# A change to a kernel

A Trainium2 kernel in raw Bass. Each change is traced through the code before it is run; then its result is given, and at the end why.

## The inputs

From the reference program:

~~~python
kernel_name = 'mk_perceiver_d1_seqx_r4_47a45c'
~~~

The reference program's inputs, by name, type and shape:

~~~text
x: float32 [16, 64, 256]
ctx_1024: float32 [16, 256, 256]
L0_xattn_Wq: float32 [256, 256]
L0_xattn_bq: float32 [256]
L0_xattn_Wk: float32 [256, 256]
L0_xattn_bk: float32 [256]
L0_xattn_Wv: float32 [256, 256]
L0_xattn_bv: float32 [256]
L0_xattn_Wo: float32 [256, 256]
L0_xattn_bo: float32 [256]
L0_attn_W_qkv: float32 [768, 256]
L0_attn_b_qkv: float32 [768]
L0_attn_W_lat: float32 [16, 16]
L0_attn_b_lat: float32 [16]
L0_attn_W_proj: float32 [256, 256]
L0_attn_b_proj: float32 [256]
L0_ffn_router_w: float32 [256, 8]
L0_ffn_router_b: float32 [8]
L0_ffn_expert_up: float32 [8, 1024, 256]
L0_ffn_expert_down: float32 [8, 256, 1024]
~~~

## The kernel

This version passes the check below. Parts that the changes do not touch are left out, as marked.

~~~python
from contextlib import ExitStack
import numpy as np
import concourse.bass as bass
from concourse import mybir
F32 = mybir.dt.float32
BF16 = mybir.dt.bfloat16
U32 = mybir.dt.uint32
ALU = mybir.AluOpType
ACT = mybir.ActivationFunctionType
AX_X = mybir.AxisListType.X
P = 128
B, L, D = 16, 64, 256
LC = 256
H = 16
HD = D // H
T = B * L // P
BT = P // L
KC = D // P
G = 4
NJ = KC * G
E, DFF = 8, 1024
FC = DFF // P
EPS = 1e-5
SCALE = HD ** -0.5
MASKED = -1e30
EVALS = 5
ND = 5
ROWS = {0: 8, T - 1: 7}
COMMON = 5
def thirds(a, b):
    n = b - a
    ends = [a, a + (n + 2) // 3, a + (n + 2) // 3 + (n + 1) // 3, b]
    return list(zip(ends, ends[1:]))
def dve_rows(t):
    return thirds(0, ROWS.get(t, COMMON))
def act_rows(t):
    return [(5, 8), (8, 12), (12, 16)] if ROWS.get(t, COMMON) == 5 else thirds(ROWS[t], BT * NJ)
MAX_BLOCKS = 2 * B * L // P + E - 1
NEWTON = 24
OFF_BY = 1e-3
C3 = 2.0
ORDER = {
    "PE": """
        B:warm_turn2 C:turn2 F:v1+ B:flag C:attend2 B:again0 F:stats B:tau B:weights0 F:norm B:again1 B:weights1 F:queries B:attend
        C:proj B:out F:keys B:norm2 C:router B:qkv F:scores0 F:scores1 B:latent B:warm_windows B:windows F:scores2 F:warm_scores3 C:logits F:scores3
        F:v0""",
    "ACT": """
        C:turn2 F:stats C:attend2 M:sums00 M:sums01 B:weights0 M:sums02 F:norm M:sums10 B:weights1 M:sums11 M:sums12
        B:attend M:sums20 M:sums21 M:sums22 B:norm2 F:keys M:sums30 C:router B:qkv F:scores0 B:latent F:scores1
        M:sums31 M:sums32 F:scores2 F:scores3 B:exp2 M:sums40 M:sums41 M:sums42""",
    "DVE": """
        B:tau F:stats M:sums00 F:norm B:weights0 M:sums01 M:sums02 M:update0 B:weights1 F:queries M:sums10 M:sums11
        M:sums12 M:update1 M:sums20 C:proj B:out M:sums21 B:norm2 C:norm3 M:sums22 M:update2 B:qkv M:sums30 M:sums31
        M:sums32 B:latent F:start0 B:windows M:update3 C:logits M:sums40 B:sum2 F:start1 M:sums41 M:sums42 F:v0
        M:update4 M:general F:v1""",
    "POOL": """
        F:stats C:proj B:out C:router C:logits F:xb F:start0 B:windows B:sum2 F:start1""",
}
ORDER = {engine: [tuple(x.split(":")) for x in text.split()] for engine, text in ORDER.items()}
LAG = {"F": 0, "M": 1, "B": 2, "C": 3}
DRAIN = {
    "PE": """
        C:turn2:5 F:v1:7 C:attend2:5 B:flag:6 B:again0:6 B:tau:6 B:weights0:6 R:rank:0 B:again1:6 B:weights1:6 C:proj:5
        B:attend:6 B:out:6 C:router:5 B:norm2:6 B:qkv:6 E:turn:0 C:logits:5 B:latent:6 E:turn:1 E:up0:0 E:up1:0
        B:windows:6 E:up2:0 E:up3:0 B:flag:7 E:down0:0 E:down1:0 E:down2:0 E:turn:2 B:again0:7 B:tau:7 E:down3:0
        B:weights0:7 E:up0:1 E:up1:1 C:turn2:6 E:up2:1 B:again1:7 E:up3:1 B:weights1:7 E:down0:1 C:attend2:6
        B:attend:7 C:proj:6 B:out:7 E:down1:1 E:down2:1 E:down3:1 B:norm2:7 C:router:6 E:up0:2 B:qkv:7 E:up1:2
        C:logits:6 B:latent:7 E:up2:2 E:up3:2 B:windows:7 E:down0:2 E:down1:2 E:down2:2 E:turn:3 E:down3:2 E:up0:3
        E:up1:3 E:up2:3 E:up3:3 E:down0:3 E:down1:3 C:turn2:7 R:rank:1 E:down2:3 E:down3:3 E:turn:4 C:attend2:7
        E:up0:4 E:up1:4 E:up2:4 E:up3:4 C:proj:7 E:down0:4 E:down1:4 E:turn:5 E:down2:4 E:down3:4 E:turn:6 E:up0:5
        C:router:7 E:up1:5 C:logits:7 E:up2:5 E:up3:5 E:down0:5 E:down1:5 E:up0:6 E:up1:6 R:rank:2 E:down2:5 E:down3:5
        E:up2:6 E:up3:6 E:down0:6 E:down1:6 E:turn:7 E:down2:6 E:up0:7 E:down3:6 E:up1:7 E:up2:7 E:up3:7 E:down0:7
        E:down1:7 E:down2:7 E:down3:7""",
    "ACT": """
        C:turn2:5 C:attend2:5 M:sums00:7 M:sums01:7 R:exp:0 B:weights0:6 M:sums02:7 M:sums10:7 M:sums11:7 M:sums12:7
        B:weights1:6 M:sums20:7 M:sums21:7 M:sums22:7 B:attend:6 M:sums30:7 M:sums31:7 M:sums32:7 B:norm2:6 C:router:5
        M:sums40:7 B:qkv:6 M:sums41:7 M:sums42:7 B:latent:6 E:gelu0:0 E:gelu1:0 B:exp2:6 B:weights0:7 C:turn2:6
        E:gelu0:1 E:gelu1:1 B:weights1:7 E:load:2 C:attend2:6 B:attend:7 B:norm2:7 C:router:6 E:load:3 B:qkv:7
        B:latent:7 E:load:4 E:load:5 E:gelu0:2 E:gelu1:2 R:exp:1 B:exp2:7 E:gelu0:3 E:load:6 E:gelu1:3 C:turn2:7
        C:attend2:7 E:gelu0:4 E:gelu1:4 C:router:7 E:load:7 E:gelu0:5 R:exp:2 E:gelu1:5 E:gelu0:6 E:gelu1:6 E:gelu0:7
        E:gelu1:7""",
    "DVE": """
        M:sums00:7 B:tau:6 R:greatest:0 M:sums01:7 M:sums02:7 R:choose:0 M:update0:7 B:weights0:6 M:sums10:7 R:place:0
        M:sums11:7 M:sums12:7 M:update1:7 B:weights1:6 C:proj:5 M:sums20:7 M:sums21:7 M:sums22:7 M:update2:7
        M:sums30:7 M:sums31:7 B:out:6 C:norm3:5 M:sums32:7 B:norm2:6 M:update3:7 M:sums40:7 B:qkv:6 E:tokens:0
        M:sums41:7 M:sums42:7 E:turned:0 B:latent:6 E:turned:1 C:logits:5 M:update4:7 M:general:7 B:windows:6 B:tau:7
        B:sum2:6 E:gate:0 E:turned:2 B:weights0:7 B:weights1:7 C:proj:6 B:out:7 C:norm3:6 B:norm2:7 E:gate:1 B:qkv:7
        C:logits:6 R:greatest:1 B:latent:7 B:windows:7 E:turned:3 E:gate:2 B:sum2:7 R:choose:1 R:place:1 E:turned:4
        E:gate:3 C:proj:7 E:turned:5 C:norm3:7 E:gate:4 E:turned:6 C:logits:7 R:greatest:2 R:choose:2 R:place:2
        E:gate:5 E:turned:7 E:gate:6 R:blocks:2 E:gate:7""",
    "POOL": """
        R:send0:0 R:send1:0 R:send2:0 R:send3:0 R:send4:0 C:proj:5 B:out:6 C:router:5 B:windows:6 B:sum2:6 E:add:0
        C:proj:6 B:out:7 C:router:6 E:add:1 B:windows:7 B:sum2:7 E:add:2 E:add:3 C:proj:7 R:send0:1 R:send1:1 E:add:4
        C:router:7 R:send0:2 E:add:5 E:add:6 E:add:7""",
}
BANKS = {
    "norm": {"xnT": 0}, "queries": {"q": 1}, "keys": {"k0": 2, "k1": 3}, "v0": {"v0": 2}, "v1": {"v1": 1},
    "scores0": {"s0": 0, "s1": 1}, "scores1": {"s2": 2, "s3": 3}, "scores2": {"s4": 0, "s5": 1},
    "scores3": {"s6": 2, "s7": 3}, "weights0": {"t0": 4, "t1": 5, "t2": 6, "t3": 7},
    "weights1": {"t4": 4, "t5": 5, "t6": 6, "t7": 7}, "attend": {"av": 4}, "out": {"wo": 5},
    "norm2": {"x2T": 6}, "qkv": {"qk": 7, "v": 4}, "latent": {"kl": 5, "vl": 6},
    "windows": {"l0": 7, "l1": 4, "l2": 5, "l3": 6}, "turn2": {"u0": 4, "u1": 5, "u2": 6, "u3": 7},
    "attend2": {"av2": 6}, "proj": {"pr": 6}, "router": {"x3T": 5}, "logits": {"rt": 4},
    "flag": {"fl": 3}, "tau": {"uT": 3},
    "rank": {"rk": 1}, "turn": {"et": 1}, "up0": {"eh0": 0}, "up2": {"eh1": 1}, "down0": {"ed": 2},
}
def lag(stage, step):
    return LAG[stage] + step.count("+")
def plan(engine):
    whole = [(stage, step.strip("+"), p - lag(stage, step)) for p in range(T) for stage, step in ORDER[engine] if p >= lag(stage, step)]
    return whole + [(stage, step, int(t)) for stage, step, t in (x.split(":") for x in DRAIN[engine].split())]
PLAN = {engine: plan(engine) for engine in ORDER}
FILLS = {bank: [(name, t) for _, step, t in PLAN["PE"] for name, at in BANKS.get(step, {}).items() if at == bank] for bank in range(8)}
WHERE = {fill: (bank, k) for bank, fills in FILLS.items() for k, fill in enumerate(fills)}
BANK = {name: at for step in BANKS.values() for name, at in step.items()}
def fills_till(name, t):
    return WHERE[name, t][1] + 1
WARM = {"warm_scores3": ("s7", 1), "warm_turn2": ("fl", 3), "warm_windows": ("l0", 1)}
STARTS = 4
LEVELS = [4] + [7] * (EVALS - 2) + [5]
READY = [2] + [5] * (EVALS - 1)
def level(it, k):
    return sum(LEVELS[:it]) + k + 1
PER = {"update_step": sum(LEVELS), "start_step": 2 * STARTS, "stats": 2,
       "sum_act": 3 * EVALS, "sum_dve": 3 * EVALS, "off_step": 3}
ZEROED = 5
PARTS = [(0, 5), (5, T - 1), (T - 1, T)]
EARLY = 8
CAP = T + 1
ROW = D + 1 + E
KEPT_LAG = 5
A0, A1, A2 = -0.0272, 1.527, 1.368
G0, G1 = 0.00693, 0.4176
def program(nc, a, out):
    with ExitStack() as ctx:
        def sb(name, shape, dt=F32):
            return ctx.enter_context(nc.sbuf_tensor(name, shape, dt))
        sems = {}
        def sem(name):
            if name not in sems:
                sems[name] = ctx.enter_context(nc.semaphore(name))
            return sems[name]
        def due(name, t, k=1):
            return sem(name), PER.get(name, 1) * t + k
        bank = [ctx.enter_context(nc.psum_tensor(f"bank{i}", [P, 512], F32)) for i in range(8)]
        def ps(name):
            return bank[BANK[name]]
        def full(name, t):
            return sem(f"bank{BANK[name]}_full"), fills_till(name, t)
        def filled(name):
            return sem(f"bank{BANK[name]}_full"), 1
        def emptied(name):
            return sem(f"bank{BANK[name]}_free"), 1
        def read_out(name, t):
            return sem(f"bank{BANK[name]}_free"), fills_till(name, t)
        def wait_free(pe, name, t):
            before = fills_till(name, t) - 1
            if before:
                pe.wait_ge(sem(f"bank{BANK[name]}_free"), before)
# ... lines 160 to 177 left out
        ident = sb("ident", [P, P])
# ... lines 179 to 212 left out
        flag = sb("flag", [P, 1], U32)
# ... lines 214 to 234 left out
        logits = sb("logits", [P, T, E])
# ... lines 236 to 263 left out
        lists = nc.dram_tensor("lists", (E * CAP * P, ROW), F32).ap()
# ... lines 265 to 270 left out
        def w_d(name):
            return a[name].rearrange("(c p) n -> p c n", p=P)
# ... lines 273 to 282 left out
        def whole(x):
            return x[tuple(slice(None) for _ in x.shape)]
        def sp_front(sp, n, i):
            t = 2 * n + i
            if not (isinstance(n, int) and n == 0):
                sp.wait_ge(*due("xb", t - 2))
                sp.wait_ge(*due("xn1", t - 2))
                sp.wait_ge(*full("k1", t - 2))
                sp.wait_ge(*full("v0", t - 2))
                sp.wait_ge(*full("v1", t - 2))
            sp.dma_start(xin[i][:, :], x_d[bass.ds(t, 1), :, :].rearrange("t p d -> p (t d)")).then_inc(sem(f"x_in{i}"), 16)
            sp.dma_start(ctxT[i][:, :, :], c_d[:, :, bass.ds(t * (BT * LC), BT * LC)]).then_inc(sem(f"ctx_in{i}"), 16)
        def sp_keep(sp, t):
            sp.wait_ge(*read_out("pr", t))
            sp.dma_start(out_d[t, :, :], x2[:, :]).then_inc(sem("x_kept"), 16)
        def ln_stats(dve, n, x, t):
            dve.bn_stats(out=ln[n]["st"][:, :], in_=x).then_inc(sem(f"ln{n}_stats"), 1)
            dve.wait_ge(*due(f"ln{n}_stats", t))
            parted(dve)
            dve.bn_aggr(out=ln[n]["mv"][:, :], in_=ln[n]["st"][:, :]).then_inc(sem(f"ln{n}_mean"), 1)
        def ln_rstd(pool, n, t):
            pool.wait_ge(*due(f"ln{n}_mean", t))
            parted(pool)
            pool.tensor_scalar(ln[n]["ve"][:, :], ln[n]["mv"][:, 1:2], EPS, 1.0, ALU.add, ALU.mult).then_inc(sem(f"ln{n}_var"), 1)
            pool.wait_ge(*due(f"ln{n}_var", t))
            pool.tensor_tensor(ln[n]["rstd"][:, :], ln[n]["ve"][:, :], nhalf[:, :], op=ALU.pow).then_inc(sem(f"ln{n}_rstd"), 1)
        def ln_apply(dve, n, y, x, t, done):
            dve.wait_ge(*due(f"ln{n}_rstd", t))
            dve.tensor_scalar(y, x, ln[n]["mv"][:, 0:1], ln[n]["rstd"][:, :], ALU.subtract, ALU.mult).then_inc(sem(done), 1)
        def after_first(t):
            return not (isinstance(t, int) and t == 0)
        mm = nc.tensor.matmul
        def transposed(dst, src):
            for c in range(KC):
                last = nc.tensor.transpose(dst[:, c * P:(c + 1) * P], src[:, c * P:(c + 1) * P], ident[:, :])
            return last
        def times(dst, xT, w, width=D):
            for c in range(KC):
                last = mm(dst[:, 0:width], xT[:, c, :], w[:, c, :], start=(c == 0), stop=(c == KC - 1))
            return last
        def parted(eng):
            eng.sem_inc(sem(f"parted_{eng.engine.name}"), 1)
        def pe_front(pe, step, t, n, i):
            if step == "norm":
                if t == 0:
                    pe.wait_ge(sem("w_ident"), 16)
                pe.wait_ge(*due("xn1", t))
                wait_free(pe, "xnT", t)
                transposed(ps("xnT"), xn1).then_inc(*filled("xnT"))
            if step == "queries":
                if t == 0:
                    pe.wait_ge(sem("w_q"), 16)
                pe.wait_ge(*read_out("xnT", t))
                wait_free(pe, "q", t)
                for c in range(KC):
# ... lines 338 to 377 left out
        def pe_back(pe, step, t, i):
            if step == "flag":
                pe.wait_ge(*due("off_step", t, 3))
                wait_free(pe, "fl", t)
                mm(ps("fl")[:, 0:1], ones[:, :], far[:, :], start=True, stop=True).then_inc(*filled("fl"))
            if step in ("again0", "again1"):
                b = int(step[-1])
# ... lines 385 to 392 left out
            if step == "tau":
                pe.wait_ge(*due("tau", t))
                wait_free(pe, "uT", t)
                nc.tensor.transpose(ps("uT")[:, 0:P], u_out[:, :, :].rearrange("p g n -> p (g n)"), ident[:, :]).then_inc(*filled("uT"))
            if step in ("weights0", "weights1"):
# ... lines 398 to 402 left out
                for c in range(KC):
                    for g in range(G):
# ... lines 405 to 407 left out
                        if c == KC - 1:
                            last.then_inc(*filled(f"t{b * G + g}"))
            if step == "attend":
                for m in range(G, 2 * G):
                    pe.wait_ge(*read_out(f"t{m}", t))
# ... lines 413 to 423 left out
            if step == "out":
                pe.wait_ge(*read_out("av", t))
                wait_free(pe, "wo", t)
                times(ps("wo"), oT, wo).then_inc(*filled("wo"))
            if step == "norm2":
                pe.wait_ge(*due("xn2", t))
                wait_free(pe, "x2T", t)
                transposed(ps("x2T"), xn2).then_inc(*filled("x2T"))
            if step == "qkv":
                pe.wait_ge(*read_out("x2T", t))
                for f, first, count in (("qk", 0, 2 * KC), ("v", 2 * KC, KC)):
# ... lines 435 to 439 left out
                    last.then_inc(*filled(f))
            if step == "latent":
                pe.wait_ge(*read_out("qk", t))
                wait_free(pe, "kl", t)
# ... lines 444 to 451 left out
                last.then_inc(*filled("vl"))
            if step == "windows":
                pe.wait_ge(*read_out("qk", t))
                pe.wait_ge(*read_out("kl", t))
                for g in range(G):
                    wait_free(pe, f"l{g}", t)
                for m in range(BT * KC):
                    b, c = divmod(m, KC)
                    for g in range(G):
                        last = mm(ps(f"l{g}")[:, m * L:(m + 1) * L],
                                  q2[32 * g:32 * g + 32, c, b, :, :].rearrange("p h q -> p (h q)"),
                                  klT[32 * g:32 * g + 32, c, b * L:(b + 1) * L], start=True, stop=True)
                        if m == BT * KC - 1:
                            last.then_inc(*filled(f"l{g}"))
            if step == "turn2":
                pe.wait_ge(*due("weights2", t))
                parted(pe)
                for g in range(G):
                    wait_free(pe, f"u{g}", t)
                    parted(pe)
                    for n in range(BT * KC):
                        last = nc.tensor.transpose(ps(f"u{g}")[0:L, n * P:(n + 1) * P], a2[:, g, n, :], ident[:, :])
                    last.then_inc(*filled(f"u{g}"))
            if step == "attend2":
                pe.wait_ge(*read_out("vl", t))
                parted(pe)
                for g in range(G):
                    pe.wait_ge(*read_out(f"u{g}", t))
                parted(pe)
                wait_free(pe, "av2", t)
                parted(pe)
                for b in range(BT):
                    for c in range(KC):
                        for g in range(G):
                            for par in range(2):
                                last = mm(ps("av2")[32 * g:32 * g + 32, c * P + b * L:c * P + (b + 1) * L],
                                          vz2[:, b, par, c * P + 32 * g:c * P + 32 * g + 32],
                                          a2T[:, g, b * KC + c, par * L:(par + 1) * L],
                                          start=(par == 0), stop=(par == 1))
                last.then_inc(*filled("av2"))
            if step == "proj":
                pe.wait_ge(*read_out("av2", t))
                wait_free(pe, "pr", t)
                times(ps("pr"), o2T, wproj).then_inc(*filled("pr"))
            if step == "router":
                pe.wait_ge(*due("xn3", t))
                wait_free(pe, "x3T", t)
                transposed(ps("x3T"), xn3).then_inc(*filled("x3T"))
            if step == "logits":
                pe.wait_ge(*read_out("x3T", t))
                wait_free(pe, "rt", t)
                times(ps("rt"), xn3T, wr, E).then_inc(*filled("rt"))
        def flat(x):
            return x.rearrange("p a b -> p (a b)")
        def flat3(x):
            return x.rearrange("p a b c -> p (a b c)")
        def act_front(act, step, t, n, i):
            if step == "norm":
                act.wait_ge(*full("xnT", t))
                if after_first(t):
                    act.wait_ge(*full("q", t - 1))
                act.activation(flat(xn1T[:, :, :]), ps("xnT")[:, 0:D], ACT.Copy).then_inc(*emptied("xnT"))
            if step == "keys":
                if t == 0:
                    act.wait_ge(sem("w_bq"), 32)
                for c in range(KC):
                    act.wait_ge(*full(f"k{c}", t))
                    if c == 0 and not (isinstance(n, int) and n == 0):
                        act.wait_ge(*full("t7", t - 2))
                    act.activation(kT[i][:, c, :], ps(f"k{c}")[:, :], ACT.Identity, bias=bqk[:, KC + c:KC + c + 1]).then_inc(*emptied(f"k{c}"))
# ... lines 522 to 526 left out
        def act_back(act, step, t, i):
            if step in ("weights0", "weights1"):
                for m in range(G * int(step[-1]), G * int(step[-1]) + G, 2):
                    act.wait_ge(*full(f"t{m}", t))
                    if m == 0 and after_first(t):
                        act.wait_ge(*full("av", t - 1))
                    act.activation(flat3(aT[:, m, :, :, :]), ps(f"t{m}")[:, :], ACT.Relu).then_inc(*emptied(f"t{m}"))
            if step == "attend":
                act.wait_ge(*full("av", t))
                if after_first(t):
                    act.wait_ge(*full("wo", t - 1))
                act.activation(flat(oT[:, :, :]), ps("av")[:, 0:D], ACT.Copy).then_inc(*emptied("av"))
            if step == "norm2":
                act.wait_ge(*full("x2T", t))
                if after_first(t):
                    act.wait_ge(*full("v", t - 1))
                act.activation(flat(xn2T[:, :, :]), ps("x2T")[:, 0:D], ACT.Copy).then_inc(*emptied("x2T"))
            if step == "qkv":
                act.wait_ge(*full("v", t))
                if after_first(t):
                    act.wait_ge(*full("vl", t - 1))
                for c in range(KC):
                    last = act.activation(v2T[:, c, :], ps("v")[:, c * P:(c + 1) * P], ACT.Identity,
                                          bias=bqkv[:, 2 * KC + c:2 * KC + c + 1])
                last.then_inc(*emptied("v"))
            if step == "latent":
                act.wait_ge(*full("kl", t))
                if after_first(t):
                    for g in range(G):
                        act.wait_ge(*full(f"l{g}", t - 1))
# ... lines 557 to 560 left out
            if step == "turn2":
                for g in range(G):
                    act.wait_ge(*full(f"u{g}", t))
                    if g == 0 and after_first(t):
                        act.wait_ge(*full("av2", t - 1))
                    act.activation(flat(a2T[:, g, :, :]), ps(f"u{g}")[0:L, :], ACT.Copy).then_inc(*emptied(f"u{g}"))
            if step == "attend2":
                act.wait_ge(*full("av2", t))
                if after_first(t):
                    act.wait_ge(*full("pr", t - 1))
                act.activation(flat(o2T[:, :, :]), ps("av2")[:, 0:D], ACT.Copy).then_inc(*emptied("av2"))
            if step == "router":
                act.wait_ge(*full("x3T", t))
                if after_first(t):
                    act.wait_ge(*full("rt", t - 1))
                act.activation(flat(xn3T[:, :, :]), ps("x3T")[:, 0:D], ACT.Copy).then_inc(*emptied("x3T"))
        def act_evals(act, it, half, t, i):
            if it == 0:
# ... lines 579 to 590 left out
        def masked_bias(dve, dst, bias, name):
            for par in range(2):
                last = dve.tensor_scalar(dst[:, par, :].rearrange("p (c b) -> p c b", c=KC), bias.unsqueeze(2).to_broadcast([P, KC, BT]), parity[:, par:par + 1], 1.0, ALU.mult, ALU.mult)
            last.then_inc(sem(name), 1)
            dve.wait_ge(sem(name), 1)
        def masked_queries(dve, dst, name, bias):
            for par in range(2):
                last = dve.scalar_tensor_tensor(out=dst[:, :, :, par, :].rearrange("p c b q -> p (c b) q"), in0=ps(name)[:, 0:KC * P].rearrange("p (n q) -> p n q", n=KC * BT),
                                                scalar=parity[:, par:par + 1],
                                                in1=bias[:, par, :].unsqueeze(2).to_broadcast([P, KC * BT, L]),
                                                op0=ALU.mult, op1=ALU.add)
            return last
        def heads_of(x, par):
            return x.rearrange("p (h two d) -> p h two d", two=2, d=HD)[:, :, par, :]
        def dve_front(dve, step, t, n, i):
# ... lines 606 to 610 left out
            if step == "norm":
                if after_first(t):
                    dve.wait_ge(*full("xnT", t - 1))
                ln_apply(dve, 0, xn1[:, 0:D], xin[i][:, :], t, "xn1")
            if step == "queries":
# ... lines 616 to 636 left out
        def dve_back(dve, step, t, n, i):
            if step == "tau":
                dve_general_run(dve, t, i)
                dve.sem_inc(sem("tau"), 1)
# ... lines 641 to 687 left out
            if step == "proj":
                dve.wait_ge(*full("pr", t))
                dve.wait_ge(*due("x1b", t))
                if after_first(t):
                    dve.wait_ge(sem("x_kept"), 16 * t)
                dve.tensor_tensor(x2[:, :], ps("pr")[:, 0:D], x1b[:, :], op=ALU.add).then_inc(*emptied("pr"))
                dve.wait_ge(*read_out("pr", t))
                ln_stats(dve, 2, x2[:, :], t)
            if step == "norm3":
                if after_first(t):
                    dve.wait_ge(*full("x3T", t - 1))
                    dve.wait_ge(*due("x3_kept", t - 1))
                ln_apply(dve, 2, xn3[:, :], x2[:, :], t, "xn3")
            if step == "logits":
                dve.wait_ge(*full("rt", t))
                dve.tensor_tensor(logits[:, bass.ds(t, 1), :].rearrange("p t e -> p (t e)"), ps("rt")[:, 0:E], brr[:, :], op=ALU.add).then_inc(*emptied("rt"))
        def dve_stats(dve, b, t, i):
            for g in range(G):
                dve.wait_ge(*read_out(f"s{b * G + g}", t))
            for j in range(NJ):
                last = dve.bn_stats(out=st[i][:, b, j, :], in_=s_sb[i][:, b, j, :])
            last.then_inc(sem("stats"), 1)
        def dve_evals(dve, it, half, t, i):
            if it == 0:
# ... lines 712 to 724 left out
        def by_group(x):
            return x.rearrange("p (b g c) -> p b g c", b=BT, c=KC)
        def dve_update(dve, it, t):
            def rows(x):
                return x.rearrange("p b j -> p (b j)")
            def link(k, ins):
                ins.then_inc(sem("update_step"), 1)
                dve.wait_ge(*due("update_step", t, level(it, k)))
# ... lines 733 to 761 left out
        def dve_general(dve, t, i):
            dve.wait_ge(*due("update_step", t, level(EVALS - 1, LEVELS[-1] - 1)))
            dve.tensor_scalar(off16[:, :], f_it[:, EVALS - 1, :, :].rearrange("p b j -> p (b j)"), 1.0, 1.0, ALU.subtract, ALU.mult).then_inc(sem("off_step"), 1)
            dve.wait_ge(*due("off_step", t, 1))
            dve.tensor_reduce(off[:, :], off16[:, :], axis=AX_X, op=ALU.max, apply_absolute_value=True).then_inc(sem("off_step"), 1)
            dve.wait_ge(*due("off_step", t, 2))
            dve.tensor_scalar(far[:, :], off[:, :], OFF_BY, 1.0, ALU.is_gt, ALU.mult).then_inc(sem("off_step"), 1)
        def dve_general_run(dve, t, i):
            dve.wait_ge(*full("fl", t))
            dve.tensor_copy(flag[:, :], ps("fl")[:, 0:1]).then_inc(*emptied("fl"))
            dve.wait_ge(*read_out("fl", t))
            parted(dve)
            rows_far = dve.value_load(flag[0:1, 0:1], min_val=0, max_val=P)
# ... lines 775 to 803 left out
        def pool_start(pool, b, t, i):
            def link(k, ins):
                ins.then_inc(sem("start_step"), 1)
                pool.wait_ge(*due("start_step", t, STARTS * b + k))
                parted(pool)
            mean2, squares, root, curved, center, near, far = [guess[:, b, m, :] for m in range(7)]
            halves = st[i][:, b, :, :]
            pool.wait_ge(*due("stats", t, b + 1))
            pool.tensor_tensor(mean2, halves[:, :, 1], halves[:, :, 4], op=ALU.add)
            link(1, pool.tensor_tensor(squares, halves[:, :, 2], halves[:, :, 5], op=ALU.add))
# ... lines 814 to 820 left out
        def pool_front(pool, step, t, n, i):
            if step == "stats":
                ln_rstd(pool, 0, t)
            if step in ("start0", "start1"):
                pool_start(pool, int(step[-1]), t, i)
            if step == "xb":
# ... lines 827 to 832 left out
                pool.wait_ge(sem(f"x_in{i}"), n * 16 + 16)
                if not (isinstance(n, int) and n == 0):
                    pool.wait_ge(*read_out("wo", t - 2))
                pool.tensor_tensor(xb[i][:, :], xin[i][:, :], bor[:, :], op=ALU.add).then_inc(sem("xb"), 1)
        def pool_back(pool, step, t, n, i):
            if step == "out":
                ln_rstd(pool, 1, t)
                if after_first(t):
                    pool.wait_ge(*read_out("pr", t - 1))
                pool.tensor_tensor(x1b[:, :], x1[:, :], bpr[:, :], op=ALU.add).then_inc(sem("x1b"), 1)
            if step == "windows":
                pool.wait_ge(*due("max2", t))
                pool.tensor_tensor(e2[:, :, :, :].rearrange("p g n k -> p (g n) k"), a2[:, :, :, :].rearrange("p g n k -> p (g n) k"),
                                   mx2[:, :, :].rearrange("p g n -> p (g n)").unsqueeze(2).to_broadcast([P, G * BT * KC, L]),
                                   op=ALU.subtract).then_inc(sem("shifted2"), 1)
            if step == "sum2":
                pool.wait_ge(*due("rsum2", t))
                pool.tensor_tensor(a2[:, :, :, :].rearrange("p g n k -> p (g n) k"), e2[:, :, :, :].rearrange("p g n k -> p (g n) k"),
                                   rs2[:, :, :].rearrange("p g n -> p (g n)").unsqueeze(2).to_broadcast([P, G * BT * KC, L]),
                                   op=ALU.mult).then_inc(sem("weights2"), 1)
            if step == "proj":
                ln_rstd(pool, 2, t)
            if step == "router":
                pool.wait_ge(*due("xn3", t))
                pool.tensor_copy(x3_all[:, t, 0:D], xn3[:, :]).then_inc(sem("x3_kept"), 1)
        def pe_warm(pe, step, t):
            name, times_over = WARM[step]
            wait_free(pe, name, t)
            for _ in range(times_over):
                mm(ps(name)[:, :], ident[:, :], flat(wk[:, :, :]), start=True, stop=True)
        def pe_step(pe, stage, step, t):
            if step in WARM:
                return pe_warm(pe, step, t)
            if stage == "F":
                pe_front(pe, step, t, *divmod(t, 2))
            if stage in "BC":
                pe_back(pe, step, t, t % 2)
            if stage == "R":
                pe_route(pe, step, t)
            if stage == "E":
                pe_early(pe, step, t)
        def act_step(act, stage, step, t):
            if stage == "F":
                act_front(act, step, t, *divmod(t, 2))
            if stage == "M":
                act_evals(act, int(step[4]), int(step[5]), t, t % 2)
            if stage in "BC":
                act_back(act, step, t, t % 2)
            if stage == "R":
                act_route(act, step, t)
            if stage == "E":
                act_early(act, step, t)
        def dve_step(dve, stage, step, t):
            if stage == "F":
                dve_front(dve, step, t, *divmod(t, 2))
            if stage == "M":
                if step.startswith("sums"):
                    dve_evals(dve, int(step[4]), int(step[5]), t, t % 2)
                elif step.startswith("update"):
                    dve_update(dve, int(step[6]), t)
                else:
                    dve_general(dve, t, t % 2)
            if stage in "BC":
# ... lines 896 to 900 left out
        def pool_step(pool, stage, step, t):
            if stage == "F":
                pool_front(pool, step, t, *divmod(t, 2))
            if stage in "BC":
                pool_back(pool, step, t, *divmod(t, 2))
            if stage == "R":
                pool_route(pool, step, t)
            if stage == "E":
                pool_early(pool, step, t)
        def passes(eng, engine, one_step, before_back=None):
            back = False
            for stage, step, t in PLAN[engine]:
                if stage == "B" and not back:
                    back = True
                    eng.wait_ge(sem("w_back"), 16 * len(loads_back))
                    if before_back:
                        before_back(eng)
                one_step(eng, stage, step, t)
        route_steps = [0]
        def link(dve, ins):
            ins.then_inc(sem("route_step"), 1)
            route_steps[0] += 1
            dve.wait_ge(sem("route_step"), route_steps[0])
        def tiled(x):
            return x.rearrange("p (t e) -> p t e", e=E)
        def act_route(act, step, part):
            t0, t1 = PARTS[part]
            act.wait_ge(sem("logits_shifted"), part + 1)
            act.activation(flat(ex3[:, t0:t1, :]), flat(rt_a[:, t0:t1, :]), ACT.Exp).then_inc(sem("router_exp"), 1)
        def dve_route(dve, step, part):
            if step == "greatest":
                dve_greatest(dve, part)
            if step == "choose":
                dve_choose(dve, part)
            if step == "place":
                dve_place(dve, part)
            if step == "blocks":
                dve_blocks(dve)
        def dve_greatest(dve, part):
            t0, t1 = PARTS[part]
            dve.wait_ge(*read_out("rt", t1 - 1))
            link(dve, dve.tensor_reduce(rt_r[:, 0, t0:t1], logits[:, t0:t1, :], axis=AX_X, op=ALU.max))
            dve.tensor_tensor(rt_a[:, t0:t1, :], logits[:, t0:t1, :], rt_r[:, 0, t0:t1].unsqueeze(2).to_broadcast([P, t1 - t0, E]),
                              op=ALU.subtract).then_inc(sem("logits_shifted"), 1)
        def dve_choose(dve, part):
            t0, t1 = PARTS[part]
            def per_tile(k):
                return rt_r[:, k, t0:t1]
            def spread(k):
                return rt_r[:, k, t0:t1].unsqueeze(2).to_broadcast([P, t1 - t0, E])
            def of(x):
                return x[:, t0:t1, :]
# ... lines 953 to 993 left out
        def dve_blocks(dve):
            link(dve, dve.tensor_tensor(count[:, 4, :], held[:, 1, :], count[:, 7, :], op=ALU.add))
            link(dve, dve.tensor_tensor(count[:, 0, :], count[:, 4, :], floor[:, :], op=ALU.subtract))
            link(dve, dve.tensor_tensor(over[:, :, :], count[:, 0, :].unsqueeze(2).to_broadcast([P, E, T - 1]),
                                        steps[:, :].unsqueeze(1).to_broadcast([P, E, T - 1]), op=ALU.is_gt))
            link(dve, dve.tensor_reduce(count[:, 1, :], over[:, :, :], axis=AX_X, op=ALU.add))
            link(dve, dve.tensor_scalar(count[:, 2, :], count[:, 1, :], 1.0, 1.0, ALU.add, ALU.mult))
            link(dve, dve.tensor_tensor(summed[:, :, :], count[:, 2, :].unsqueeze(1).to_broadcast([P, E, E]), before8[:, :, :], op=ALU.mult))
            link(dve, dve.tensor_reduce(count[:, 3, :], summed[:, :, :], axis=AX_X, op=ALU.add))
            dve.tensor_copy(blocks[:, 0:E], count[:, 2, :]).then_inc(sem("blocks"), 1)
            dve.tensor_copy(blocks[:, E:2 * E], count[:, 3, :]).then_inc(sem("blocks"), 1)
        SEEDS = {"result_ready": 1, "turned": 1, "meta": 1, "token": 1, "meta_next": 1}
        SETS = 5
        LATE = [3, 4, 5, 6, 7, 0, 1, 2]
        FIRST = [0, 1, 0, 1, 2, 3, 4, 0]
        HOME = FIRST[:]
        HOME[0], HOME[1], HOME[2] = FIRST[3], FIRST[4], FIRST[5]
        def pair(x):
            return x[:, 0:KC * DFF].rearrange("p (c f) -> p c f", c=KC), x[:, KC * DFF:].rearrange("p (f d) -> p f d", f=FC)
# ... lines 1013 to 1017 left out
        def expert_loop(eng, each_block, at_expert=None):
            eng.wait_ge(sem("blocks"), 2)
            for e in LATE:
                if at_expert:
                    at_expert(eng, e)
                n = eng.value_load(blocks[0:1, e:e + 1], min_val=1, max_val=T)
                first = eng.value_load(blocks[0:1, E + e:E + e + 1], min_val=0, max_val=MAX_BLOCKS - 1)
                with eng.Fori(0, n) as j:
                    each_block(eng, first + j, e, j + (e * CAP + (1 if e < EARLY else 0)))
        def pe_turn():
            return transposed(bank[3], xe)
        def weights_in(e):
            return sem(f"w_exp{e}"), 32
        def pe_expert_weights(pe, e):
            pe.wait_ge(sem(f"w_late{e}"), 32) if e < 3 else pe.wait_ge(*weights_in(e))
            parted(pe)
        def pe_block(pe, g, e, _):
# ... lines 1035 to 1049 left out
        def act_block(act, g, e, at):
            for h in range(2):
                act.wait_ge(sem("up"), g * 2 + (h + 1))
                act.activation(flat(hT[:, 4 * h:4 * h + 4, :]), bank[h][:, :], ACT.Gelu).then_inc(sem("hidden"), 1)
        def act_expert_weights(act, e):
            if e in (4, 5, 6):
                before = act.value_load(blocks[0:1, E + e:E + e + 1], min_val=1, max_val=MAX_BLOCKS - 1)
                act.wait_ge(sem("down"), before)
                parted(act)
                expert_up(act, e - 4, HOME[e - 4], f"w_late{e - 4}")
                expert_down(act, e - 4, HOME[e - 4], f"w_late{e - 4}")
        def dve_turned(dve, g):
            dve.wait_ge(sem("turned"), g + (1 + SEEDS["turned"]))
            dve.tensor_copy(flat(xeT[:, :, :]), bank[3][:, 0:D]).then_inc(sem("rows_turned"), 1)
            dve.wait_ge(sem("rows_in"), g * 16 + 16)
            dve.wait_ge(sem("meta"), g + SEEDS["meta"])
            dve.tensor_copy(meta_next[:, :], xe[:, D:ROW]).then_inc(sem("meta_next"), 1)
        def dve_block(dve, g, e, _):
            dve.wait_ge(sem("result_ready"), g + SEEDS["result_ready"])
            dve.wait_ge(sem("meta_next"), g + 1 + SEEDS["meta_next"])
            dve.wait_ge(sem("token"), g + SEEDS["token"])
            dve.tensor_copy(meta[:, :], meta_next[:, :]).then_inc(sem("meta"), 1)
            dve_turned(dve, g + 1)
            dve.wait_ge(sem("meta"), g + 1 + SEEDS["meta"])
            dve.wait_ge(sem("result_added"), g * 16 + 16 * (EARLY + 1))
            dve.tensor_copy(token[:, :], meta[:, 0:1]).then_inc(sem("token"), 1)
            dve.wait_ge(sem("down"), g + 1)
            dve.tensor_scalar(ye[:, :], bank[2][:, 0:D], meta[:, 1 + e:2 + e], 1.0, ALU.mult, ALU.mult).then_inc(sem("result_ready"), 1)
        def pool_block(pool, g, e, _):
            pool.wait_ge(sem("token"), g + (1 + SEEDS["token"]))
            pool.wait_ge(sem("result_ready"), g + (1 + SEEDS["result_ready"]))
            parted(pool)
            pool.indirect_dma_start(out=out, out_offset=bass.IndirectOffsetOnAxis(ap=token[:, 0:1], axis=0),
                                    in_=ye[:, :], in_offset=None, compute_op=ALU.add).then_inc(sem("result_added"), 16)
        def sp_block(sp, g, e, at):
            sp.wait_ge(sem("turned"), g + SEEDS["turned"])
            sp.wait_ge(sem("meta_next"), g + SEEDS["meta_next"])
            parted(sp)
            sp.dma_start(xe[:, :], lists_d[bass.ds(at, 1), :, :].rearrange("t p d -> p (t d)")).then_inc(sem("rows_in"), 16)
        def blocks_till(eng):
            e = LATE[-1]
            return eng.value_load(blocks[0:1, e:e + 1], min_val=1, max_val=T) + \
                eng.value_load(blocks[0:1, E + e:E + e + 1], min_val=0, max_val=MAX_BLOCKS - 1)
        def expert_up(eng, e, at=None, name=None):
            eng.dma_start(up_of[FIRST[e] if at is None else at][:, :, :], up_d[:, :, e, :]).then_inc(sem(name or f"w_exp{e}"), 16)
        def expert_down(eng, e, at=None, name=None):
            eng.dma_start(down_of[FIRST[e] if at is None else at][:, :, :], dn_d[:, :, e, :]).then_inc(sem(name or f"w_exp{e}"), 16)
        def pool_first_experts(pool):
            parted(pool)
            expert_up(pool, 0)
            expert_down(pool, 0)
            expert_up(pool, 1)
            expert_down(pool, 1)
            pool.wait_ge(sem("zeros"), 1)
            pool.dma_start(out_d[T, :, :], zeros).then_inc(sem("result_added"), 16)
            pool.tensor_copy(x3_all[:, :, D], ids[:, :]).then_inc(sem("ids_kept"), 1)
# ... lines 1106 to 1118 left out
        def pe_route(pe, step, part):
            t0, t1 = PARTS[part]
            pe.wait_ge(sem("selected"), part + 1)
            wait_free(pe, "rk", part)
            for s in range(t1 - t0):
                mm(ps("rk")[:, s * E:(t1 - t0) * E], ones[:, :] if s else earlier[:, :], selected[:, t0 * E:(t1 - s) * E],
                   start=(s == 0), stop=(s == t1 - t0 - 1))
            mm(ps("rk")[:, T * E:T * E + (t1 - t0) * E], ones[:, :], selected[:, t0 * E:t1 * E], start=True, stop=True)\
                .then_inc(*filled("rk"))
        def pool_route(pool, step, part):
            t = PARTS[part][0] + int(step[4:])
            if step == "send0":
                pool.wait_ge(sem("lists_zeroed"), 16)
                pool.wait_ge(sem("ids_kept"), 1)
                pool.wait_ge(sem("gates"), part + 1)
                pool.wait_ge(sem("slots"), 2 * part + 2)
            pool.wait_ge(*due("x3_kept", t))
            for k in range(2):
                pool.indirect_dma_start(out=lists, out_offset=bass.IndirectOffsetOnAxis(ap=list_slot[:, k, t:t + 1], axis=0),
                                        in_=x3_all[:, t, :], in_offset=None).then_inc(sem("scattered" if part else "scattered_early"), 16)
        early = s_sb[0][:, :, :, :].rearrange("p b j k -> p (b j k)")
        rows8 = early[:, 0:EARLY * ROW].rearrange("p (e r) -> p e r", e=EARLY)
# ... lines 1141 to 1143 left out
        def sp_early_rows(sp):
            sp.wait_ge(*due("tau", T - 2))
            sp.wait_ge(sem("scattered_early"), 16 * 2 * PARTS[0][1])
            sp.dma_start(rows8, lists.rearrange("(e n p) r -> n p e r", n=CAP, p=P)[0, :, 0:EARLY, :]).then_inc(sem("early_rows"), 16)
# ... lines 1148 to 1175 left out
        def act_early(act, step, e):
            if step.startswith("gelu"):
# ... lines 1178 to 1181 left out
                if e == 0 and h == 0:
                    act.wait_ge(*due("tau", T - 2))
                act.activation(flat(hT[:, 4 * h:4 * h + 4, :]), ps(f"eh{h}")[:, :], ACT.Gelu).then_inc(*emptied(f"eh{h}"))
            if step == "load":
                if FIRST[e] in FIRST[:e]:
                    act.wait_ge(*full("ed", max(k for k in range(e) if FIRST[k] == FIRST[e])))
                elif FIRST[e] == 2:
                    act.wait_ge(*due("tau", T - 1))
                else:
                    act.wait_ge(*full("av", T - 1))
# ... lines 1192 to 1207 left out
        def pool_early(pool, step, e):
            if e == 0:
                pool.wait_ge(sem("x_kept"), 16 * PARTS[0][1])
                pool.wait_ge(sem("tokens"), 1)
            pool.wait_ge(*read_out("ed", e))
            pool.indirect_dma_start(out=out, out_offset=bass.IndirectOffsetOnAxis(ap=token8[:, e:e + 1], axis=0),
                                    in_=ye8, in_offset=None, compute_op=ALU.add).then_inc(sem("result_added"), 16)
        def pool_blocks(pool):
            pool.wait_ge(sem("x_kept"), 16 * T)
            expert_loop(pool, pool_block)
# ... lines 1218 to 1240 left out
        def _(pe):
            passes(pe, "PE", pe_step)
            for i in range(4):
                pe.wait_ge(sem(f"bank{i}_free"), len(FILLS[i]))
            pe.wait_ge(sem("blocks"), 2)
            pe.wait_ge(sem("rows_in"), 16)
            pe_turn().then_inc(sem("turned"), 1)
            expert_loop(pe, pe_block, at_expert=pe_expert_weights)
        @block.scalar
        def _(act):
            for dst, src, name in loads_act:
                act.dma_start(whole(dst), src).then_inc(sem(name), 16)
            passes(act, "ACT", act_step)
            expert_loop(act, act_block, at_expert=act_expert_weights)
        @block.vector
        def _(dve):
            dve.memset(zeros, 0.0).then_inc(sem("zeros"), 1)
            dve.wait_ge(sem("zeros"), 1)
            passes(dve, "DVE", dve_step)
            for name, seed in SEEDS.items():
                dve.sem_inc(sem(name), seed)
            dve_turned(dve, 0)
            expert_loop(dve, dve_block)
        @block.gpsimd
        def _(pool):
            for dst, value in ((nhalf, -0.5), (phalf, 0.5)):
                pool.memset(whole(dst), value).then_inc(sem("halves"), 1)
            pool.wait_ge(sem("halves"), 2)
            passes(pool, "POOL", pool_step, before_back=pool_first_experts)
            pool_blocks(pool)
INPUTS = ["x", "ctxT", "wq", "wk", "wv", "wo", "wqkv", "wproj", "wlat", "wr", "bqk", "bqkv", "blatk",
          "bv", "bo", "blatv", "bproj", "br", "ident", "pick", "parity", "wbias", "order8", "earlier", "steps", "before8", "home", "blank", "floor", "ids", "upT", "downT"]
def layouts(i):
    def c(x):
        return np.ascontiguousarray(x)
    def column(b):
        return c(b.reshape(-1, P).T)
    def rows(b):
        return c(np.broadcast_to(b.reshape(1, -1), (P, b.size)))
# ... lines 1280 to 1297 left out
    return {
# ... lines 1299 to 1303 left out
        "blatk": c(np.tile(i["L0_attn_b_lat"], heads).reshape(P, 1)),
        "bv": rows(i["L0_xattn_bv"]), "bo": rows(i["L0_xattn_bo"]), "blatv": rows(np.tile(i["L0_attn_b_lat"], H)),
        "bproj": rows(i["L0_attn_b_proj"]), "br": rows(i["L0_ffn_router_b"]),
        "ident": np.eye(P, dtype=np.float32), "pick": pick, "parity": parity, "wbias": c(np.tile(wbias, (2, 1))),
        "order8": np.tile(np.arange(E, 0, -1, dtype=np.float32), (P, 1)),
        "earlier": np.triu(np.ones((P, P), np.float32), 1),
        "steps": np.tile(P * np.arange(1, T, dtype=np.float32), (P, 1)),
        "floor": np.tile(np.where(np.arange(E) < EARLY, P, 0).astype(np.float32), (P, 1)),
        "home": np.tile(P * CAP * np.arange(E, dtype=np.float32), (P, 1)),
# ... lines 1313 to 1317 left out
def kernel(**inputs):
    import concourse.bacc as bacc
    from concourse.bass_utils import run_bass_kernel_spmd
    arrays = layouts({k: np.asarray(v) for k, v in inputs.items()})
    nc = bacc.Bacc("TRN2", target_bir_lowering=False, num_devices=1)
    aps = {n: nc.dram_tensor(f"in_{n}", arrays[n].shape, F32, kind="ExternalInput").ap() for n in INPUTS}
    out = nc.dram_tensor("out", ((T + 1) * P, D), F32, kind="ExternalOutput").ap()
    program(nc, aps, out)
    got = run_bass_kernel_spmd(nc, [{f"in_{n}": arrays[n] for n in INPUTS}], core_ids=[0])
    return got.results[0]["out"][0:B * L].reshape(B, L, D)
~~~

## The check

Each version is built for the chip and then run in the instruction-level simulator with its race detector on. The run must end, and the outputs must be finite and agree with the reference within bounds. A version can fail by a data race, a semaphore race, a deadlock, NaN or inf, wrong values, a read of memory that it has not written, or a refusal by the build. The simulator fills memory that was never written with NaN and refuses most reads of bytes that still belong to an earlier tile.

## Change 1, to the kernel above

~~~diff
--- before.py
+++ after.py
@@ -41,7 +41,7 @@
 C3 = 2.0
 ORDER = {
     "PE": """
-        B:warm_turn2 C:turn2 F:v1+ B:flag C:attend2 B:again0 F:stats B:tau B:weights0 F:norm B:again1 B:weights1 F:queries B:attend
+        B:warm_turn2 C:turn2 F:v1+ C:attend2a B:flag C:attend2b B:again0 F:stats B:tau B:weights0 F:warm_norm F:norm B:again1 B:weights1 F:queries B:attend
         C:proj B:out F:keys B:norm2 C:router B:qkv F:scores0 F:scores1 B:latent B:warm_windows B:windows F:scores2 F:warm_scores3 C:logits F:scores3
         F:v0""",
     "ACT": """
@@ -60,13 +60,13 @@
 LAG = {"F": 0, "M": 1, "B": 2, "C": 3}
 DRAIN = {
     "PE": """
-        C:turn2:5 F:v1:7 C:attend2:5 B:flag:6 B:again0:6 B:tau:6 B:weights0:6 R:rank:0 B:again1:6 B:weights1:6 C:proj:5
-        B:attend:6 B:out:6 C:router:5 B:norm2:6 B:qkv:6 E:turn:0 C:logits:5 B:latent:6 E:turn:1 E:up0:0 E:up1:0
-        B:windows:6 E:up2:0 E:up3:0 B:flag:7 E:down0:0 E:down1:0 E:down2:0 E:turn:2 B:again0:7 B:tau:7 E:down3:0
-        B:weights0:7 E:up0:1 E:up1:1 C:turn2:6 E:up2:1 B:again1:7 E:up3:1 B:weights1:7 E:down0:1 C:attend2:6
-        B:attend:7 C:proj:6 B:out:7 E:down1:1 E:down2:1 E:down3:1 B:norm2:7 C:router:6 E:up0:2 B:qkv:7 E:up1:2
-        C:logits:6 B:latent:7 E:up2:2 E:up3:2 B:windows:7 E:down0:2 E:down1:2 E:down2:2 E:turn:3 E:down3:2 E:up0:3
-        E:up1:3 E:up2:3 E:up3:3 E:down0:3 E:down1:3 C:turn2:7 R:rank:1 E:down2:3 E:down3:3 E:turn:4 C:attend2:7
+        C:turn2:5 F:v1:7 C:attend2a:5 C:attend2b:5 B:flag:6 B:again0:6 B:tau:6 B:weights0:6 R:rank:0 B:again1:6
+        B:weights1:6 C:proj:5 B:attend:6 B:out:6 C:router:5 B:norm2:6 B:qkv:6 E:turn:0 C:logits:5 B:latent:6 E:turn:1
+        E:up0:0 E:up1:0 B:windows:6 E:up2:0 E:up3:0 B:flag:7 E:down0:0 E:down1:0 E:down2:0 E:turn:2 B:again0:7 B:tau:7
+        E:down3:0 B:weights0:7 E:up0:1 E:up1:1 C:turn2:6 E:up2:1 B:again1:7 E:up3:1 B:weights1:7 E:down0:1 C:attend2a:6
+        C:attend2b:6 B:attend:7 C:proj:6 B:out:7 E:down1:1 E:down2:1 E:down3:1 B:norm2:7 C:router:6 E:up0:2 B:qkv:7 E:up1:2
+        C:logits:6 B:latent:7 E:up2:2 E:up3:2 B:windows:7 E:down0:2 E:down1:2 E:down2:2 E:turn:3 E:down3:2 E:up0:3 E:up1:3
+        E:up2:3 E:up3:3 E:down0:3 E:down1:3 C:turn2:7 R:rank:1 E:down2:3 E:down3:3 E:turn:4 C:attend2a:7 C:attend2b:7
         E:up0:4 E:up1:4 E:up2:4 E:up3:4 C:proj:7 E:down0:4 E:down1:4 E:turn:5 E:down2:4 E:down3:4 E:turn:6 E:up0:5
         C:router:7 E:up1:5 C:logits:7 E:up2:5 E:up3:5 E:down0:5 E:down1:5 E:up0:6 E:up1:6 R:rank:2 E:down2:5 E:down3:5
         E:up2:6 E:up3:6 E:down0:6 E:down1:6 E:turn:7 E:down2:6 E:up0:7 E:down3:6 E:up1:7 E:up2:7 E:up3:7 E:down0:7
@@ -100,7 +100,7 @@
     "weights1": {"t4": 4, "t5": 5, "t6": 6, "t7": 7}, "attend": {"av": 4}, "out": {"wo": 5},
     "norm2": {"x2T": 6}, "qkv": {"qk": 7, "v": 4}, "latent": {"kl": 5, "vl": 6},
     "windows": {"l0": 7, "l1": 4, "l2": 5, "l3": 6}, "turn2": {"u0": 4, "u1": 5, "u2": 6, "u3": 7},
-    "attend2": {"av2": 6}, "proj": {"pr": 6}, "router": {"x3T": 5}, "logits": {"rt": 4},
+    "attend2a": {"av2": 6}, "proj": {"pr": 6}, "router": {"x3T": 5}, "logits": {"rt": 4},
     "flag": {"fl": 3}, "tau": {"uT": 3},
     "rank": {"rk": 1}, "turn": {"et": 1}, "up0": {"eh0": 0}, "up2": {"eh1": 1}, "down0": {"ed": 2},
 }
@@ -115,7 +115,7 @@
 BANK = {name: at for step in BANKS.values() for name, at in step.items()}
 def fills_till(name, t):
     return WHERE[name, t][1] + 1
-WARM = {"warm_scores3": ("s7", 1), "warm_turn2": ("fl", 3), "warm_windows": ("l0", 1)}
+WARM = {"warm_scores3": ("s7", 1), "warm_turn2": ("fl", 3), "warm_windows": ("l0", 1), "warm_norm": ("xnT", 1)}
 STARTS = 4
 LEVELS = [4] + [7] * (EVALS - 2) + [5]
 READY = [2] + [5] * (EVALS - 1)
@@ -472,7 +472,7 @@
                     for n in range(BT * KC):
                         last = nc.tensor.transpose(ps(f"u{g}")[0:L, n * P:(n + 1) * P], a2[:, g, n, :], ident[:, :])
                     last.then_inc(*filled(f"u{g}"))
-            if step == "attend2":
+            if step == "attend2a":
                 pe.wait_ge(*read_out("vl", t))
                 parted(pe)
                 for g in range(G):
@@ -480,7 +480,8 @@
                 parted(pe)
                 wait_free(pe, "av2", t)
                 parted(pe)
-                for b in range(BT):
+            if step in ("attend2a", "attend2b"):
+                for b in range(BT // 2) if step == "attend2a" else range(BT // 2, BT):
                     for c in range(KC):
                         for g in range(G):
                             for par in range(2):
@@ -488,6 +489,7 @@
                                           vz2[:, b, par, c * P + 32 * g:c * P + 32 * g + 32],
                                           a2T[:, g, b * KC + c, par * L:(par + 1) * L],
                                           start=(par == 0), stop=(par == 1))
+            if step == "attend2b":
                 last.then_inc(*filled("av2"))
             if step == "proj":
                 pe.wait_ge(*read_out("av2", t))
~~~

### Trace

1. Hunks, in the order of the diff.
   - ORDER["PE"]: `B:flag C:attend2` becomes `C:attend2a B:flag C:attend2b`. `F:warm_norm` is put in front of `F:norm`. Banks 6, 3 and 0.
   - DRAIN["PE"]: each `C:attend2:t` (5, 6, 7) becomes `C:attend2a:t C:attend2b:t`, adjacent, and the lines are rewrapped.
   - BANKS: key `attend2` becomes `attend2a`, still `{"av2": 6}`.
   - WARM: new entry `"warm_norm": ("xnT", 1)`, which is bank 0 and reads `ident` and `wk`.
   - pe_back: the waits stay under `attend2a`. The loop over `b` is split between the two steps. The increment of `bank6_full` moves to `attend2b`.

2. Do the fill tables stay right? FILLS walks PLAN["PE"] and takes names from `BANKS.get(step, {})`. `attend2a` gives av2 once, and `attend2b` gives nothing. Between the two only `B:flag` is issued, and it fills bank 3. The k-th increment of `bank6_full` is therefore still the k-th entry of FILLS[6]. `warm_norm` has no entry in BANKS, so it adds no fill to bank 0, and pe_warm increments nothing. The counts agree.

3. Does the rewrapped DRAIN lose a step? Reading both lists across: after `weights1:6` come `proj:5 attend:6 out:6 router:5`. After `down0:1` come `attend2a:6 attend2b:6 attend:7 proj:6 out:7`. After `turn:4` come `attend2a:7 attend2b:7 up0:4`. Nothing is lost, doubled or swapped.

4. Do the halves cover the old loop? BT = 128 // 64 = 2. `attend2a` takes `range(1)`, so b = 0. `attend2b` takes `range(1, 2)`, so b = 1. The conditional expression after `in` selects the whole iterable. The columns are `c * P + b * L` up to `+ L`: 0:64 and 128:192 for b = 0, then 64:128 and 192:256 for b = 1. Each pair with `start=(par == 0), stop=(par == 1)` opens and closes inside one step, so the flag matmul in bank 3 falls inside no open group. `last` is bound by the loop before `last.then_inc(*filled("av2"))` in `attend2b`.

5. Could ACT read av2 after only half? `act.wait_ge(*full("av2", t))` needs the increment on the last matmul of `attend2b`. The Trainium skill's TensorE page states that matmuls start and complete in program order, so both halves are written by then. The next `turn2` write of a2T waits on `full("av2", t - 1)`, which now comes after the second half has read a2T. ACT still names its own step `attend2`, which act_back matches. `attend2b` has no waits of its own, but a2T, vz2 and bank 6 are held until that same increment for a2T and bank 6. The writer of vz2 lies in dve_back's omitted lines and is not guessed at.

6. Can the new order lock up? In pass p, `attend2a` for tile p-3 waits for `read_out("vl")` and for `read_out("u0..u3")`. ACT empties the u banks in `C:turn2`, the first item of its pass p, needing `full("u{g}")` from PE's turn2, which is already issued, and `full("av2", t - 1)` from the previous pass. Neither printed wait asks for flag of tile p-2. `attend2b` then stands behind flag, just as the whole attend2 did: flag waits for `off_step` of tile p-2, produced by DVE's `M:general` in its pass p-1, which precedes `C:proj` of pass p. No printed wait closes a cycle.

7. Now `warm_norm`. pe_step tests `if step in WARM` first and calls pe_warm, so pe_front's own waits are not met. The body is `wait_free(pe, name, t)` followed by `mm(ps(name)[:, :], ident[:, :], flat(wk[:, :, :]), start=True, stop=True)`. wk flattened has KC * D = 512 columns, one fp32 bank, and both operands are in SBUF, so the form is legal and is the one the other warm steps use.

8. Middle trip, t = 4. The fill of bank 0 before xnT(4) is s4(3). wait_free waits until `bank0_free` covers it, so the warm matmul overwrites only a bank that has been read out. The transposes follow on the same engine, and ACT waits for `full("xnT", 4)`, which only they raise. The stale product in columns 256:512 is not read by `ps("xnT")[:, 0:D]`. This trip is sound.

9. First trip, t = 0. The lag of F is 0, so plan places the step in pass p = 0. The B and C items of the PE list are dropped there (p < 2 and p < 3), and `F:v1+` needs p >= 1. What remains ahead is `F:stats` and then `F:warm_norm`. `fills_till("xnT", 0) - 1` is 0, so `if before:` is false and there is no wait at all. Who has established that `ident` has arrived? The PE wait is `if t == 0: pe.wait_ge(sem("w_ident"), 16)`, inside the `norm` step, which is issued after `warm_norm`. The block for PE starts straight with `passes(pe, "PE", pe_step)`. The `w_back` wait in passes comes with the first stage B, in pass 2.

10. Does something earlier cover it? A handler for `F:stats` on PE, if any, is in pe_front's omitted lines, as is the wait for wk. The printed `norm` branch still holds the first visible wait for `w_ident`, and the wait for `w_q` comes even later, at `queries`. wk is first needed by `keys`, after both. So the warm matmul of t = 0 reads `ident` and `wk` while the DMAs that load them are unordered with it.

11. Do the older warm steps share this? `warm_turn2` and `warm_windows` are stage B, first met at p = 2, after `norm` and `keys` of tile 0. `warm_scores3` is F but stands behind `norm`, `keys` and `scores0`. Only `warm_norm` stands ahead of the load waits.

12. What shows first? The DMA write of ident or wk and the PE read touch the same SBUF bytes with no semaphore between them. The Trainium skill's DMA page says that only the full completion count shows that the data has landed. PE reaches this matmul with no printed wait in front, so the bytes may also still be unwritten NaN. Its result in bank 0 is discarded: the transposes overwrite columns 0:256 and s0 takes the bank later. Output values would hardly show it. The unordered pair exists on every schedule.

13. Weighing: the attend2 split closes through the single increment in `attend2b` and the in-order PE. The certain fault is `warm_norm` at t = 0, ahead of `w_ident` and of any visible wait for wk. The forecast is a data race between the weight loads and the PE read, with a read of never-written memory as the second possible face of the same fault.

Verdict before the run: it fails with a data race (chance of passing: 6 in 100).

### Result

The version failed with a data race.

~~~text
RaceCondition: Single-core race (core 0)
READ(ident) without proper synchronization with prior op WRITE(ident) that updates w_ident to 16, but this READ only waited on w_ident >= 0. The prior op is SDMA packets on HWDGE queue of Activation (qActDynamicHW) engines 0,1,2,3,4,5,6,7,8,9,10,11,12,13,14,15 (#0 on engine 0).
Prior Instruction I-3999 : ACT DMACopy out=[dt.float32@ident_set:[[128, 128], [1, 128]]] in=[dt.float32@in_ident_set:[[128, 128], [1, 128]]] queue=qActDynamicHW mode=Copy oob_is_err=True cce_op=AluOpType.bypass single_packet=False ant_dge_precooked=True  update:S[w_ident]+=16
Current Instruction I-495 :  PE Matmult out=[dt.float32@bank0_set:[[512, 128], [1, 512]]] in=[dt.float32@wk_set:[[512, 128], [1, 512]], dt.float32@ident_set:[[128, 128], [1, 128]]] start_tensor_calc=True stop_tensor_calc=True tile_size=(128, 128) tile_position=(0, 0) 
~~~

## Trying a fix

Steps 9 and 10 found it: PE Matmult I-495 reads `ident` having waited only `w_ident >= 0`, while ACT's DMA I-3999 raises it to 16. `wk` is equally uncovered. The repair must keep tile 0's warm matmul from preceding both loads; its `wk` wait is unprinted, so skipping it suits.

~~~diff
--- before.py
+++ after.py
@@ -859,4 +859,6 @@
                 pool.tensor_copy(x3_all[:, t, 0:D], xn3[:, :]).then_inc(sem("x3_kept"), 1)
         def pe_warm(pe, step, t):
+            if step == "warm_norm" and t == 0:
+                return
             name, times_over = WARM[step]
             wait_free(pe, name, t)
~~~

The first `warm_norm` matmul now comes at tile 1, after `norm` of tile 0 waited for `w_ident` and after `keys` of tile 0, which likely holds the wait for `wk`. Fill counts do not move, since the warm matmul increments nothing, and the other warm steps keep tile 0. The remaining risk is a fault hidden behind this one, mainly an unprinted wait that guards `vz2` across the split `attend2`. Chance of passing: 90 in 100.

The patched version passed the check.

The run confirms, in the simulator and not on a chip, that without tile 0's warm matmul no race is reported, and that the split `attend2` passes beside it. The patch cures the fault by removing the early read and adds no wait. It gives up `warm_norm` for tile 0, one of eight tiles. That `keys` holds the wait for `wk` remains a guess at left-out lines. Waits for both loads in front of tile 0's warm matmul would also order it, but the semaphore for the load of `wk` is not printed.

## Why change 1 failed

The deciding rule comes from the Trainium skill's DMA page: only the full completion count shows that the data has landed, and here no wait puts PE's read of `ident` behind that count. That the product is thrown away does not excuse the read.

Before the change, the order of PE's list protected these lines. The other warm steps follow `norm` of tile 0, which waits for `w_ident`, and nothing printed on PE read `ident` ahead of it.

On a chip the operands could be stale, but the code discards the product: ACT reads `ps("xnT")[:, 0:D]`, which the transposes rewrite, and the warm product is likewise overwritten in later tiles of the patched version. The outputs would therefore likely be unharmed; not run.

The trace in hindsight. Step 9 decided it: the first trip has no bank wait, and the load wait stands behind the warm matmul. Step 11 rightly separates the older warm steps, whose first trips follow `norm` of tile 0. The counts of steps 4 and 8 hold on recounting.

Steps 5 and 10 touch left-out lines, for the writer of `vz2` and the wait for `wk`. The first result confirms the pair on `ident`, while the pair on `wk` stays unnamed. The patched version keeps the `attend2a`/`attend2b` split and `warm_norm` for later tiles, and its pass supports steps 2 to 6 and 8 for the simulator only.

To carry over. When a filler matmul is placed earlier in an engine's order, trace its first trip and check that every operand's load is ordered before it, by a wait ahead of it on that engine or through a chain of semaphores over other engines, even if its result is thrown away.
